# A change to a kernel

A Trainium2 kernel in raw Bass. Each change is traced through the code before it is run; then its result is given, and at the end why.

## The inputs

From the reference program:

~~~python
kernel_name = 'mk_xattn_ffn_d1_seqx_r4_265f0b'
~~~

The reference program's inputs, by name, type and shape:

~~~text
x: float32 [8, 112, 512]
ctx_512: float32 [8, 375, 128]
L0_xattn_Wq: float32 [512, 512]
L0_xattn_Wkv_expand: float32 [1024, 128]
L0_xattn_Wout: float32 [512, 512]
L0_ffn_gate_weight: float32 [8, 512]
L0_ffn_gate_up_weights: float32 [8, 704, 512]
L0_ffn_down_weights: float32 [8, 512, 352]
L0_ffn_shared_gate_up: float32 [1408, 512]
L0_ffn_shared_down: float32 [512, 704]
~~~

## The kernel

This version passes the check below. Parts that the changes do not touch are left out, as marked.

~~~python
import numpy as np
import concourse.bass as bass
from concourse import mybir
from concourse.alu_op_type import AluOpType as ALU
ACT = mybir.ActivationFunctionType
F32 = mybir.dt.float32
U32 = mybir.dt.uint32
I32 = mybir.dt.int32
F32R = mybir.dt.float32r
AX = mybir.AxisListType
P = 128
LN_EPS = 1e-5
MASKED = -3.0e38
class SbufMap:
# ... lines 15 to 21 left out
    def tensor(self, name, shape, dtype=F32):
        return self.inside([self.region(4 * int(np.prod(shape[1:]))), None], name, shape, dtype)
    def inside(self, cursor, name, shape, dtype=F32):
        nbytes = -(-4 * int(np.prod(shape[1:])) // 32) * 32
        t = self.nc.alloc_sbuf_tensor_at(name, shape, dtype, offset=cursor[0])
        cursor[0] += nbytes
        assert cursor[1] is None or cursor[0] <= cursor[1], name
        return t
def build(nc, x, ctxT, wqT, wkvT, woT, gateT, guT, dnT, sguT, sdnT, out):
    NB, SQ, H = x.shape
    L = ctxT.shape[0]
    C = H // P
    HD = 32
    NH = H // HD
    R = P // HD
    E = guT.shape[0]
    F = dnT.shape[1]
    FS = sdnT.shape[0]
    T = NB * SQ
    TOPK = 2
    NT = (TOPK * T + E * (P - 1)) // P
    FK = [(k, min(P, F - k)) for k in range(0, F, P)]
    FSK = [(k, min(P, FS - k)) for k in range(0, FS, P)]
    NJ = len(FSK)
# ... lines 46 to 48 left out
    GU, DN = C * 2 * F, len(FK) * H
    w_exp_at = m.region(4 * E * (GU + DN))
    w_gu = nc.alloc_sbuf_tensor_at("w_gu", [P, E * GU], F32, offset=w_exp_at)
    w_dn = nc.alloc_sbuf_tensor_at("w_dn", [P, E * DN], F32, offset=w_exp_at + 4 * E * GU)
    shared_at = m.region(4 * 2 * (C * 2 * F + len(FK) * H))
    shared_end = m.at
    xres = m.tensor("xres", [SQ, NB, H])
    x2T_at = m.region(4 * C * T)
    ident = m.tensor("ident", [P, P])
    small = [m.at, nc.sbuf_usable_end]
    def loaded_and_split(cursor, name, shape):
        at = cursor[0]
        raw = m.inside(cursor, name, shape)
        lo = nc.alloc_sbuf_tensor_at(name + "_lo", shape, F32R, offset=at)
        return raw, (m.inside(cursor, name + "_hi", shape, F32R), lo)
    w_gate, w_gate2 = loaded_and_split(small, "w_gate", [P, C, E])
    BLK = 4
    NBLK = NB // BLK
    W = BLK * SQ
# ... lines 68 to 78 left out
    lgT = m.inside(small, "lgT", [E, T])
    att = [w_exp_at, shared_at]
    wq_at = att[1] - 2 * 4 * C * H
    w_q, w_q2 = loaded_and_split([wq_at, att[1]], "w_q", [P, C, H])
    w_kv, w_kv2 = loaded_and_split(att, "w_kv", [P, 2 * H])
    w_o, w_o2 = loaded_and_split(att, "w_o", [P, C, H])
    ctx, ctx2 = loaded_and_split(att, "ctx", [P, NB, SQ])
    mask = m.inside(att, "mask", [SQ, C, SQ])
    xn = [m.inside(att, f"xn{i}", [SQ, H]) for i in range(2)]
    xnT = []
    for k, cursor in enumerate((att, [x2T_at, x2T_at + 4 * C * T])):
        xnT.append(tuple(m.inside(cursor, f"xnT{k}_{part}", [P, C, W], F32R) for part in ("hi", "lo")))
    qT = [m.inside(att, f"qT{i}", [P, C, W]) for i in range(NBLK)]
    kT = [m.inside(att, f"kT{i}", [P, C, W]) for i in range(NBLK)]
    v_sb = m.inside(att, "v_sb", [SQ, H])
    score_at = [sg_end, shared_end - 2 * 4 * 2 * H]
    score = [m.inside(score_at, f"score{r}", [SQ, C, SQ]) for r in range(R)]
    prob = [m.inside(att, f"prob{r}", [SQ, C, SQ]) for r in range(R)]
    probT = [m.inside(att, f"probT{r}", [SQ, C, SQ]) for r in range(R)]
    oT = tuple(nc.alloc_sbuf_tensor_at(f"oT_{part}", [P, C, SQ], F32R, offset=at)
               for part, at in (("hi", act0_at), ("lo", act0_at + 4 * W)))
    x2T = (nc.alloc_sbuf_tensor_at("x2T_hi", [P, C, T], F32R, offset=x2T_at),
           nc.alloc_sbuf_tensor_at("x2T_lo", [P, C, T], F32R, offset=wq_at))
    keep = [att[0], wq_at]
    keep_from = keep[0]
    XW = H + 8
    x2n = m.inside(keep, "x2n", [SQ, NB, XW])
    token = x2n[:, :, H:H + 1].bitcast(I32)
    weight = x2n[:, :, H + 1]
    dn_end = [w_exp_at + 4 * (E * GU + (e + 1) * DN) for e in range(E)]
    n_early = sum(end <= keep_from for end in dn_end)
    n_late = sum(end > wq_at for end in dn_end)
    loop = [x2T_at, x2T_at + 4 * C * T]
# ... lines 112 to 123 stand in the diff
    negmax = sb("negmax", [SQ, R, C])
    rowsum = sb("rowsum", [SQ, R, C])
    rrow = sb("rrow", [SQ, R, C])
    bn1, mv1, var1, rstd1 = (sb(n, [SQ, NB, k]) for n, k in (("bn1", 6), ("mv1", 2), ("var1", 1), ("rstd1", 1)))
    bn2, mv2, var2, rstd2 = (sb(n, [SQ, NB, k]) for n, k in (("bn2", 6), ("mv2", 2), ("var2", 1), ("rstd2", 1)))
    minus_half = sb("minus_half", [SQ, 1])
    sb = lambda name, shape, dtype=F32: m.inside(keep, name, shape, dtype)
    tri = sb("tri", [SQ, SQ])
    ones = sb("ones", [SQ, P])
    down8 = sb("down8", [SQ, NB, E])
    below = sb("below", [P, E, E])
    thresh = sb("thresh", [P, E, T // P])
    tile_no = sb("tile_no", [1, NT, E])
    rt = lambda name: sb(name, [SQ, NB, E])
    logit, pexp, prb, eq, cand, oh1, oh2, prb2 = (rt(n) for n in "logit pexp prb eq cand oh1 oh2 prb2".split())
    rv = lambda name: sb(name, [SQ, NB])
    lmax, lsum, lrec, first1, first2 = (rv(n) for n in "lmax lsum lrec first1 first2".split())
    picked = sb("picked", [SQ, NB + 1, E])
    before = sb("before", [SQ, NB + 1, E])
    count = sb("count", [P, E])
    overs = sb("over", [P, E, T // P])
    tiles = sb("tiles", [P, E])
    tilesb = sb("tilesb", [P, E, E])
    base = sb("base", [P, E])
    rank = rt("rank")
    slot = rt("slot")
    slot1 = rt("slot1")
    slot2 = rt("slot2")
# ... lines 152 to 168 stand in the diff
        "ctx_hi ctx_lo wkv_hi wkv_lo wkv_lo2 wq_hi wq_lo wq_lo2 wo_hi wo_lo wg_hi wg_lo wsg_hi wsg_lo wsd_hi wsd_lo "
# ... lines 170 to 182 stand in the diff
            def load_ctx(k):
                at = slice(k * BLK, (k + 1) * BLK)
                sp.dma_start(ctx[:, at, :], ctxT[:, at, 0:SQ]).then_inc(s[f"ctx{k}"], 16)
            load_ctx(0)
            sp.dma_start(xres[:, 0, :], x[0]).then_inc(s["x0"], 16)
            sp.dma_start(w_kv[:, :], wkvT).then_inc(s["wkv"], 16)
            sp.dma_start(xres[:, 1:BLK, :], x[1:BLK].rearrange("b q d -> q b d")).then_inc(s["x0b"], 16)
            sp.dma_start(w_q[:, :, :], wqT.rearrange("(c p) d -> p c d", p=P)).then_inc(s["wq"], 16)
            sp.dma_start(xres[:, BLK:NB, :], x[BLK:NB].rearrange("b q d -> q b d")).then_inc(s["xrest"], 16)
            load_ctx(1)
            sp.dma_start(w_o[:, :, :], woT.rearrange("(c p) d -> p c d", p=P)).then_inc(s["wo"], 16)
            sp.dma_start(w_gate[:, :, :], gateT).then_inc(s["wgate"], 16)
            def load_sg(j):
                k, w = FSK[j]
                for n in range(2):
                    sp.dma_start(w_sg[j % 2][:, :, n * w:(n + 1) * w], sguT[:, :, n * FS + k:n * FS + k + w])\
                        .then_inc(s[f"wsg{j % 2}"], 16)
            def load_sd(j):
                k, w = FSK[j]
                sp.dma_start(w_sd[j % 2][0:w, :], sdnT[k:k + w, :]).then_inc(s[f"wsd{j % 2}"], 16)
            for j in range(2):
                load_sg(j)
                load_sd(j)
# ... lines 206 to 212 stand in the diff
                k2 = F // P * P
                at = w_dn[:, e * DN:(e + 1) * DN].rearrange("p (k d) -> p k d", d=H)
                sp.dma_start(at[:, 0:k2 // P, :],
                             dnT[e, 0:k2, :].rearrange("(k p) d -> p k d", p=P)).then_inc(sem, 16)
                sp.dma_start(at[0:F - k2, k2 // P, :], dnT[e, k2:F, :]).then_inc(sem, 16)
            sp.wait_ge(s["op"], NB)
            def next_sg(j):
                sp.wait_ge(s["sg"], NBLK * (j - 1))
                load_sg(j)
            def next_sd(j):
                sp.wait_ge(s["sdn"], NB * (j - 1))
                load_sd(j)
            def load_x(i):
                sp.dma_start(xs_in[:, 0:H], xs_dram[bass.ds(i * P, P), 0:H]).then_inc(s["xin"], 16)
            for e in range(0, 2):
                load_gu(e, s["we"])
            next_sg(2)
            for e in range(2, 5):
                load_gu(e, s["we"])
            next_sg(3)
            next_sd(2)
            for e in range(5, E):
                load_gu(e, s["we"])
            for e in range(n_early):
                load_dn(e, s["we"])
            next_sg(4)
# ... lines 239 to 245 stand in the diff
            load_x(0)
            for e in range(n_early, E - n_late):
                load_dn(e, s["we"])
            next_sd(5)
            sp.dma_start(dest[:, :, :], xs_dram[:, H:H + 2].bitcast(U32).rearrange("(n p) o -> p n o", p=P),
                         allow_slow_non_contiguous=True).then_inc(s["dest"], 16)
            sp.wait_ge(s["sg"], NBLK * NJ)
            for e in range(E - n_late, E):
                load_dn(e, s["we_late"])
# ... lines 255 to 261 stand in the diff
            start_sum(NB - 1, NB)
            sp.wait_ge(s["Tx"], 2)
            load_x(2)
            sp.wait_ge(s["sres"], NB * NJ)
            start_sum(NB - BLK, NB - 1)
            with sp.Fori(3, NT) as i:
# ... lines 268 to 276 stand in the diff
            def own(ins):
                cnt[0] += 1
                ins.then_inc(s["sel"], 1)
                pool.wait_ge(s["sel"], cnt[0])
            own(pool.memset(ident[:, :], 0.0))
            pool.affine_select(out=ident[:, :], in_=ident[:, :], compare_op=ALU.not_equal, fill=1.0, base=0,
                               pattern=[[-1, P]], channel_multiplier=1).then_inc(s["const"], 1)
            pool.memset(minus_half[:, :], -0.5).then_inc(s["const"], 1)
            pool.memset(no_row[:, :], 0.0).then_inc(s["zt"], 1)
            pool.wait_ge(s["zt"], 1)
            pool.iota(no_row[:, H:H + 1].bitcast(I32), [[0, 1]], base=T, channel_multiplier=1).then_inc(s["zt"], 1)
            own(pool.memset(mask[:, :, :], 0.0))
# ... lines 289 to 291 left out
            def normalised(b):
                r = R - 1
                pool.wait_ge(s["rr"], R * (b + 1))
                pool.tensor_tensor(prob[r][:, :, :], prob[r][:, :, :],
                                   rrow[:, r, :].unsqueeze(2).to_broadcast([SQ, C, SQ]), ALU.mult)\
                    .then_inc(s["prob3"], 1)
            def rstd(n, stats, var, rs, mv, own_sem, done):
                pool.wait_ge(s[stats], n + 1)
                pool.tensor_scalar(var[:, n, :], mv[:, n, 1:2], LN_EPS, 1.0, ALU.add, ALU.mult).then_inc(s[own_sem], 1)
# ... lines 301 to 304 left out
            pool.tensor_tensor(w_kv2[1][:, H:2 * H], w_kv[:, H:2 * H], w_kv2[0][:, H:2 * H].bitcast(F32), ALU.subtract)\
# ... lines 306 to 328 left out
            own(pool.iota(thresh[:, :, :], [[0, E], [P, T // P]], base=0, channel_multiplier=0,
# ... lines 330 to 333 left out
            own(pool.memset(x2n[:, :, H:XW], 0.0))
            pool.iota(token, [[SQ, NB], [0, 1]], base=0, channel_multiplier=1).then_inc(s["tok"], 1)
# ... lines 336 to 341 left out
                rstd(n, "st2", var2, rstd2, mv2, "rs2a", "rs2b")
            pool.wait_ge(s["zero"], 16)
            pool.wait_ge(s["x2n"], NB)
            pool.wait_ge(s["pos"], 2)
            pool.wait_ge(s["tok"], 1)
            def scatter(k, sem):
                for b in range(NB):
                    pool.indirect_dma_start(
                        out=xs_dram[:, :], out_offset=bass.IndirectOffsetOnAxis(ap=slot_i[:, k, b:b + 1], axis=0),
                        in_=x2n[:, b, :], in_offset=None).then_inc(s[sem], 16)
            scatter(0, "scat1")
            pool.wait_ge(s["scat1"], 16 * NB)
# ... lines 354 to 410 stand in the diff
                for c in range(C):
                    ins = pe.transpose(dst[:, c * SQ:(c + 1) * SQ], src[:, c * P:(c + 1) * P], ident[0:SQ, 0:SQ])
                return ins
            def product(dst, terms, start=True, stop=True, first=0, last=None):
                passes = [(a[i], b[j]) for a, b in terms for i, j in ((1, 0), (0, 1), (0, 0))]
                for n, (a, b) in list(enumerate(passes))[first:last]:
                    ins = pe.matmul(dst, a, b, start=start and n == 0, stop=stop and n == len(passes) - 1)
                return ins
            def both(pair, *at):
                return tuple(t[at] for t in pair)
            every = slice(None)
            def t1(n, bank_):
                pe.wait_ge(s["xn"], n + 1)
                transposes(bank_, xn[n % 2]).then_inc(s["T1"], 1)
            def q_proj(k, j, bank_):
                product(bank_[:, 0:W], [(both(w_q2, every, c, slice(j * P, (j + 1) * P)), both(xnT[k], every, c, every))
                                        for c in range(C)]).then_inc(s["Q"], 1)
            def k_proj(k, j, bank_):
                product(bank_[:, 0:W], [(both(w_kv2, every, slice(j * P, (j + 1) * P)),
                                         both(ctx2, every, slice(k * BLK, (k + 1) * BLK), every))]).then_inc(s["K"], 1)
            def v_proj(n):
                product(A[0:SQ, :], [(both(ctx2, every, n, every), both(w_kv2, every, slice(H, 2 * H)))])\
                    .then_inc(s["V"], 1)
            def out_proj(n, first, last):
                pe.wait_ge(s["oT_hi"], n + 1)
                pe.wait_ge(s["oT_lo"], n + 1)
                ins = product(D[0:SQ, :], [(both(oT, every, c, every), both(w_o2, every, c, every))
                                           for c in range(C)], first=first, last=last)
                if last == 3 * C:
                    ins.then_inc(s["op"], 1)
            def t2(n):
                pe.wait_ge(s["x2n"], n + 1)
                for c in range(C):
                    ins = pe.transpose(B[:, c * SQ:(c + 1) * SQ], x2n[:, n, c * P:(c + 1) * P], ident[0:SQ, 0:SQ])
                ins.then_inc(s["T2"], 1)
            def scores(b):
# ... lines 447 to 450 left out
                for r, c in sorted(order) if b == 0 else order:
                    rows = slice(HD * r, HD * (r + 1))
                    ins = pe.matmul(S[r][0:SQ, c * SQ:(c + 1) * SQ], qT[k][rows, c, cols], kT[k][rows, c, cols],
                                    start=True, stop=True)
                    if c == C - 1:
                        ins.then_inc(s["S"], 1)
            def shared_gu(j, t, halves=(0, 1)):
# ... lines 458 to 466 left out
                for h in halves[0:-(-2 * w // P)]:
                    ins = product(dst[h][:, 0:W], [(both(w_sg2[j % 2], every, c, slice(h * P, (h + 1) * P)),
                                                    both(x2T, every, c, cols)) for c in range(C)])
                if halves[-1] == 1:
                    ins.then_inc(s["sg"], 1)
# ... lines 472 to 486 left out
            for what, value in (("wq_hi", 2), ("wq_lo", 1), ("wq_lo2", 1), ("xnT_hi", BLK), ("xnT_lo", BLK)):
                pe.wait_ge(s[what], value)
# ... lines 489 to 514 left out
            for b in range(NB):
# ... lines 516 to 527 left out
                for r in range(R):
# ... lines 529 to 551 left out
                    for c in range(C):
                        ins = pe.transpose((A, B)[r % 2][0:SQ, c * SQ:(c + 1) * SQ], prob[r][:, c, :],
                                           ident[0:SQ, 0:SQ])
                    ins.then_inc(s["PT"], 1)
# ... lines 556 to 558 left out
                for h in range(NH):
# ... lines 560 to 562 left out
                    ins = pe.matmul(CC[HD * r:HD * (r + 1), c * SQ:(c + 1) * SQ], v_sb[:, h * HD:(h + 1) * HD],
                                    probT[r][:, c, :], start=True, stop=True)
                ins.then_inc(s["O"], 1)
# ... lines 566 to 571 left out
            def t_x(i):
                pe.wait_ge(s["xin"], 16 * i + 16)
                for c in range(C):
                    ins = pe.transpose(S[2][:, c * P:(c + 1) * P], xs_in[:, c * P:(c + 1) * P], ident[:, :])
                ins.then_inc(s["Tx"], 1)
            out_bank = (B, CC, D, A)
            def shared_down(j, t):
# ... lines 579 to 583 left out
                for i in range(BLK):
                    n = NB * j + t * BLK + i
                    if n >= BLK:
                        pe.wait_ge(s["sres"], n - BLK + 1)
                    if n == BLK - 1:
                        pe.wait_ge(s["rt"], 1)
                    if n == NB + BLK - 1:
                        pe.wait_ge(s["rk"], 2)
                    product(out_bank[i][0:SQ, :], [(both(act_s2[t], slice(0, w), slice(i * SQ, (i + 1) * SQ)),
                                                    both(w_sd2[j % 2], slice(0, w), every))]).then_inc(s["sdn"], 1)
            def logits(t):
                product((CC, D)[t][0:E, 0:W], [(both(w_gate2, every, c, every), both(x2T, every, c, slice(t * W, (t + 1) * W)))
                                               for c in range(C)]).then_inc(s["lgT"], 1)
# ... lines 597 to 610 left out
            pe.wait_ge(s["lgs"], NBLK)
            for b in range(NB):
                ins = pe.transpose(A[0:SQ, b * E:(b + 1) * E], lgT[:, b * SQ:(b + 1) * SQ], ident[0:E, 0:E])
            ins.then_inc(s["lg"], 1)
# ... lines 615 to 618 left out
            pe.wait_ge(s["trip"], 1)
            pe.wait_ge(s["sres"], NB)
            pe.matmul(A[0:SQ, 0:NB * E], tri[:, :], picked[:, 0:NB, :], start=True, stop=False)
            pe.matmul(A[0:SQ, 0:NB * E], ones[:, 0:SQ], before[:, 0:NB, :], start=False, stop=True).then_inc(s["rank"], 1)
            pe.matmul(A[:, NB * E:(NB + 1) * E], ones[:, :], before[:, NB, :], start=True, stop=True)\
                .then_inc(s["rank"], 1)
# ... lines 625 to 627 left out
            for j in range(3, NJ):
# ... lines 629 to 632 left out
            shared_down(NJ - 1, 0)
            pe.wait_ge(s["sact"], NBLK * NJ)
            t_x(0)
            shared_down(NJ - 1, 1)
            def gate_up(i):
                pe.wait_ge(s["xs_hi"], i + 1)
                pe.wait_ge(s["xs_lo"], i + 1)
                for c in range(C):
                    pe.wait_ge(s["gu_hi"], C * i + c + 1)
                    pe.wait_ge(s["gu_lo"], C * i + c + 1)
                    for n, (x_, w_) in enumerate(((0, 1), (0, 0), (1, 0))):
                        for dst, f0 in ((S[0], 0), (S[1], F)):
# ... lines 645 to 690 stand in the diff
                act.activation(dst, src, ACT.Copy).then_inc(s[sem], 1)
            def as_chunks(b, w=SQ, p=P):
                return b[0:p, 0:C * w].rearrange("p (c q) -> p c q", c=C)
            def hi(dst, src, sem):
                copy_out(dst, src, sem)
            def put_xnT(n, bank_):
                act.wait_ge(s["T1"], n + 1)
                at = n % BLK * SQ
                hi(xnT[n // BLK][0][:, :, at:at + SQ], as_chunks(bank_), "xnT_hi")
            def put_qT(k, j, bank_):
                act.wait_ge(s["Q"], C * k + j + 1)
                copy_out(qT[k][:, j, :], bank_[:, 0:W], "QT")
# ... lines 703 to 705 left out
            def put_v(n):
                act.wait_ge(s["V"], n + 1)
                copy_out(v_sb[:, :], A[0:SQ, :], "Vs")
            def put_x2T(n):
                act.wait_ge(s["T2"], n + 1)
                hi(x2T[0][:, :, n * SQ:(n + 1) * SQ], as_chunks(B), "x2T_hi")
            def sg_hi(j):
                act.wait_ge(s[f"wsg{j % 2}"], 32 * (j // 2 + 1))
                w2 = 2 * FSK[j][1]
                hi(w_sg2[j % 2][0][:, :, 0:w2], w_sg[j % 2][:, :, 0:w2], "wsg_hi")
            def sd_hi(j):
                act.wait_ge(s[f"wsd{j % 2}"], 16 * (j // 2 + 1))
                w = FSK[j][1]
                hi(w_sd2[j % 2][0][0:w, :], w_sd[j % 2][0:w, :], "wsd_hi")
            def exps(b, r):
# ... lines 721 to 723 left out
                for c in range(C):
                    ins = act.activation(prob[r][:, c, :], score[r][:, c, :], ACT.Exp, bias=negmax[:, r, c:c + 1],
                                         accum_out=rowsum[:, r, c:c + 1])
                ins.then_inc(s["exp"], 1)
# ... lines 728 to 788 left out
            def shared_silu(j, t):
                w = FSK[j][1]
                act.wait_ge(s["sg"], NBLK * j + t + 1)
                act.activation(silu_s[t][0:w, :], S[2 * t][0:w, 0:W], ACT.Silu).then_inc(s["ssil"], 1)
            def shared_hi(j, t):
                w = FSK[j][1]
                n = NBLK * j + t
                if j >= 1:
                    act.wait_ge(s["sdn"], NB * (j - 1) + BLK * (t + 1))
                act.wait_ge(s["sact"], n + 1)
                hi(act_s2[t][0][0:w, :], act_s[t][0:w, :], "sact_hi")
            def put_logits(t):
                act.wait_ge(s["lgT"], t + 1)
                copy_out(lgT[:, t * W:(t + 1) * W], (CC, D)[t][0:E, 0:W], "lgs")
# ... lines 803 to 812 left out
            act.wait_ge(s["rt"], 1)
            act.activation(pexp[:, :, :], logit[:, :, :], ACT.Exp).then_inc(s["lexp"], 1)
# ... lines 815 to 818 left out
            sd_hi(2)
            for j in range(2, NJ):
                shared_silu(j, 0)
                shared_hi(j, 0)
                shared_silu(j, 1)
                shared_hi(j, 1)
                if j + 2 < NJ:
                    sg_hi(j + 2)
                if j + 1 < NJ:
                    sd_hi(j + 1)
            def xs_hi(i):
# ... lines 830 to 893 stand in the diff
                dve.bn_stats(bn[:, n, :], xres[:, n, :]).then_inc(s[own_sem], 1)
                dve.wait_ge(s[own_sem], n + 1)
                dve.bn_aggr(mv[:, n, :], bn[:, n, :]).then_inc(s[done], 1)
            def apply(n, dst, mv, rs, ready, done):
                dve.wait_ge(s[ready], n + 1)
                dve.tensor_scalar(dst, xres[:, n, :], mv[:, n, 0:1], rs[:, n, :],
                                  ALU.subtract, ALU.mult).then_inc(s[done], 1)
            def lo(parts, src, hi_sem, value, sem, at):
                dve.wait_ge(s[hi_sem], value)
                hi_, lo_ = (t[at] for t in parts)
                dve.tensor_tensor(lo_, src, hi_.bitcast(F32), ALU.subtract).then_inc(s[sem], 1)
# ... lines 905 to 912 left out
            def xnT_lo(n, bank_):
                at = n % BLK * SQ
                lo(xnT[n // BLK], as_chunks(bank_), "xnT_hi", n + 1, "xnT_lo", (slice(None), slice(None), slice(at, at + SQ)))
            def add_attention(n):
                dve.wait_ge(s["op"], n + 1)
                dve.tensor_tensor(xres[:, n, :], xres[:, n, :], D[0:SQ, :], ALU.add).then_inc(s["x1"], 1)
                dve.wait_ge(s["x1"], n + 1)
                stats(n, bn2, mv2, "bs2", "st2")
            def apply2(n):
                apply(n, x2n[:, n, 0:H], mv2, rstd2, "rs2b", "x2n")
            def x2T_lo(n):
                lo(x2T, as_chunks(B), "x2T_hi", n + 1, "x2T_lo", (slice(None), slice(None), slice(n * SQ, (n + 1) * SQ)))
# ... lines 925 to 930 left out
            def masked(b, r):
                dve.wait_ge(s["S"], R * b + r + 1)
                dve.scalar_tensor_tensor(out=score[r][:, :, :].rearrange("p c k -> p (c k)"),
                                         in0=S[r][0:SQ, 0:C * SQ], scalar=SCALE,
                                         in1=mask[:, :, :].rearrange("p c k -> p (c k)"),
                                         op0=ALU.mult, op1=ALU.add).then_inc(s["ms"], 1)
# ... lines 937 to 948 left out
            whole = slice(None)
# ... lines 950 to 1017 left out
            def shared_act(j, t):
# ... lines 1019 to 1021 left out
                if j >= 1:
                    dve.wait_ge(s["sdn"], NB * (j - 1) + BLK * (t + 1))
                up = S[2 * t + 1][0:w, 0:W] if 2 * w > P else S[2 * t][w:2 * w, 0:W]
                dve.tensor_tensor(act_s[t][0:w, :], up, silu_s[t][0:w, :], ALU.mult).then_inc(s["sact"], 1)
                lo(act_s2[t], act_s[t][0:w, :], "sact_hi", n + 1, "sact_lo", (slice(0, w), whole))
            def add_shared(j, t, banks=range(BLK)):
                for i in banks:
                    b = t * BLK + i
                    dve.wait_ge(s["sdn"], NB * j + b + 1)
                    dve.tensor_tensor(xres[:, b, :], xres[:, b, :], (B, CC, D, A)[i][0:SQ, :], ALU.add)\
                       .then_inc(s["sres"], 1)
            cnt = [0]
            def link(ins):
                cnt[0] += 1
                ins.then_inc(s["rtc"], 1)
                dve.wait_ge(s["rtc"], cnt[0])
# ... lines 1038 to 1049 left out
            dve.wait_ge(s["lg"], 1)
            dve.wait_ge(s["const"], 4)
            dve.wait_ge(s["tok"], 1)
            lg = A[0:SQ, 0:NB * E].rearrange("p (b e) -> p b e", e=E)
            link(dve.tensor_reduce(lmax[:, :], lg, AX.X, ALU.max))
            dve.tensor_tensor(logit[:, :, :], lg, over_e(lmax[:, :]), ALU.subtract).then_inc(s["rt"], 1)
            dve.wait_ge(s["lexp"], 1)
# ... lines 1057 to 1063 left out
            link(dve.tensor_tensor(picked[:, 0:NB, :], oh1[:, :, :], oh2[:, :, :], ALU.add))
            for b in range(NB):
                last = dve.tensor_tensor(before[:, b + 1, :], before[:, b, :], picked[:, b, :], ALU.add)
                if b < NB - 1:
                    link(last)
            last.then_inc(s["trip"], 1)
            add_shared(0, 0)
            shared_act(1, 0)
            add_shared(0, 1)
# ... lines 1073 to 1075 left out
            dve.wait_ge(s["rank"], 2)
            dve.tensor_copy(rank[:, :, :], A[0:SQ, 0:NB * E].rearrange("p (b e) -> p b e", e=E)).then_inc(s["rk"], 1)
            dve.tensor_copy(count[:, :], A[:, NB * E:(NB + 1) * E]).then_inc(s["rk"], 1)
            dve.wait_ge(s["rk"], 2)
            link(dve.tensor_tensor(overs[:, :, :], count[:, :].unsqueeze(2).to_broadcast([P, E, T // P]),
                                   thresh[:, :, :], ALU.is_gt))
            link(dve.tensor_reduce(tiles[:, :], overs[:, :, :], AX.X, ALU.add))
            link(dve.tensor_tensor(tilesb[:, :, :], tiles[:, :].unsqueeze(1).to_broadcast([P, E, E]),
                                   below[:, :, :], ALU.mult))
            link(dve.tensor_reduce(base[:, :], tilesb[:, :, :], AX.X, ALU.add))
            link(dve.scalar_tensor_tensor(out=slot[:, :, :], in0=base[0:SQ, :].unsqueeze(1).to_broadcast([SQ, NB, E]),
                                          scalar=float(P), in1=rank[:, :, :],
                                          op0=ALU.mult, op1=ALU.add))
            link(dve.tensor_tensor(slot1[:, :, :], slot[:, :, :], oh1[:, :, :], ALU.mult))
            link(dve.tensor_tensor(slot2[:, :, :], slot[:, :, :], oh2[:, :, :], ALU.mult))
            with nc.allow_low_precision(reason="slots are whole numbers under 2^24, exact in both types"):
                dve.tensor_reduce(slot_i[:, 0, :], slot1[:, :, :], AX.X, ALU.add).then_inc(s["pos"], 1)
                dve.tensor_reduce(slot_i[:, 1, :], slot2[:, :, :], AX.X, ALU.add).then_inc(s["pos"], 1)
# ... lines 1094 to 1102 stand in the diff
                    add_shared(j - 1, t)
                    shared_act(j, t)
                if j + 2 < NJ:
                    sg_lo(j + 2)
                if j + 1 < NJ:
                    sd_lo(j + 1)
            add_shared(NJ - 1, 0)
# ... lines 1110 to 1158 stand in the diff
    from concourse.bass_utils import run_bass_kernel_spmd
    def by_rows(w):
        t = np.swapaxes(np.asarray(w), -1, -2)
        t = t.reshape(*t.shape[:-2], t.shape[-2] // P, P, t.shape[-1])
        return np.swapaxes(t, -3, -2)
    arrays = {
        "x": x,
        "ctxT": np.asarray(ctx_512).transpose(2, 0, 1),
        "wqT": np.asarray(L0_xattn_Wq).T,
        "wkvT": np.asarray(L0_xattn_Wkv_expand).T,
        "woT": np.asarray(L0_xattn_Wout).T,
        "gateT": by_rows(L0_ffn_gate_weight),
        "guT": by_rows(L0_ffn_gate_up_weights),
        "dnT": np.swapaxes(np.asarray(L0_ffn_down_weights), 1, 2),
        "sguT": by_rows(L0_ffn_shared_gate_up),
        "sdnT": np.asarray(L0_ffn_shared_down).T,
    }
# ... lines 1176 to 1182 stand in the diff
~~~

## The check

Each version is built for the chip and then run in the instruction-level simulator with its race detector on. The run must end, and the outputs must be finite and agree with the reference within bounds. A version can fail by a data race, a semaphore race, a deadlock, NaN or inf, wrong values, a read of memory that it has not written, or a refusal by the build. The simulator fills memory that was never written with NaN and refuses most reads of bytes that still belong to an earlier tile.

## Change 1, to the kernel above

~~~diff
--- before.py
+++ after.py
@@ -112,12 +112,13 @@
     pair = lambda cursor, name, shape: tuple(m.inside(cursor, f"{name}_{part}", shape, F32R) for part in ("hi", "lo"))
     xsT = pair(loop, "xsT", [P, C, P])
     silu_e = m.inside(loop, "silu_e", [P, F])
-    act_e = m.inside(loop, "act_e", [P, len(FK) * P])
-    actT_e = pair(loop, "actT_e", [P, len(FK), P])
+    act_e = m.inside(loop, "act_e", [P, F])
+    actT_split = pair(loop, "actT_split", [P, P])
+    actT_plain = m.inside(loop, "actT_plain", [P, len(FK) - 1, P])
     y_sb = [m.inside(loop, f"y_sb{i}", [P, H]) for i in range(2)]
     parts = [shared_at, shared_end]
     gu2 = pair(parts, "gu", [P, C, 2 * F])
-    dn2 = pair(parts, "dn", [P, len(FK), H])
+    dn2 = pair(parts, "dn", [P, H])
     sb = lambda name, shape, dtype=F32: m.inside(small, name, shape, dtype)
     xs_in = sb("xs_in", [P, XW])
     no_row = xs_in
@@ -152,17 +153,13 @@
     slot_i = m.inside(small, "slot_i", [SQ, TOPK, NB], U32)
     started = sb("started", [1, NT, E])
     eid_f = sb("eid_f", [1, NT])
-    pair_f = sb("pair_f", [1, NT - 1])
     eid = m.inside(small, "eid", [1, NT], I32)
     second_w = m.inside(small, "second_w", [SQ, NB])
     dest = m.inside(small, "dest", [P, NT, 2], U32)
-    dest_i = [m.inside(small, f"dest_i{i}", [P, 2], U32) for i in range(2)]
-    eid2 = m.inside(small, "eid2", [1, NT - 1], I32)
     bank = [nc.alloc_psum_tensor(f"bank{i}", [P, 512], F32) for i in range(8)]
     S = bank[0:4]
     A, B, CC, D = bank[4:8]
     xs_dram = nc.dram_tensor("xs_dram", [NT * P, XW], F32, kind="Internal")
-    sum_dram = nc.dram_tensor("sum_dram", [T + P, H], F32, kind="Internal")
     names = (
         "x0 x0b xrest wq wkv wo wgate ctx0 ctx1 wsg0 wsg1 wsd0 wsd1 we we_late "
         "const zt sel zero "
@@ -170,13 +167,10 @@
         "bs1 st1 rs1a rs1b xn T1 xnT_hi xnT_lo Q QT K KT V Vs "
         "S ms mask exp rr prob prob3 PT probT O oT_hi oT_lo "
         "op x1 bs2 st2 rs2a rs2b x2n T2 x2T_hi x2T_lo "
-        "lgT lgs lg rt rtc lexp trip rank rk pos scat1 w2 scat2 tok ysum0 dest dest_i "
+        "lgT lgs lg rt rtc lexp trip rank rk pos scat1 w2 scat2 tok ysum0 dest "
         "sg ssil sact sact_hi sact_lo sdn sres "
-        "pad pad_act xin Tx xs_hi xs_lo gu_hi gu_lo dn_hi dn_hi2 dn_lo dn_lo2 dn_lo_end eg esil eact Ta aT_hi aT_lo edn ey yst out").split()
+        "xin Tx xs_hi xs_lo gu_hi gu_lo dn_hi dn_lo eg esil eact Ta aT_hi aT_lo aT edn_split edn ey yst").split()
     s = {n: nc.alloc_semaphore(f"s_{n}") for n in names}
-    def wait_alone(eng, sem, value):
-        eng.wait_ge(sem, value)
-        eng.nop(nofuse=True)
     with nc.Block() as block:
         @block.sync
         def _(sp):
@@ -206,7 +200,7 @@
             sp.wait_ge(s["zt"], 2)
             sp.dma_start(xs_dram[:, :].rearrange("(n p) d -> p n d", p=P),
                          no_row[:, :].unsqueeze(1).to_broadcast([P, NT, XW])).then_inc(s["zero"], 16)
-            sp.dma_start(sum_dram[T:T + P, :], no_row[:, 0:H]).then_inc(s["ysum0"], 16)
+            sp.dma_start(out[T:T + P, :], no_row[:, 0:H]).then_inc(s["ysum0"], 16)
             def load_gu(e, sem):
                 sp.dma_start(w_gu[:, e * GU:(e + 1) * GU], guT[e].rearrange("p c f -> p (c f)")).then_inc(sem, 16)
             def load_dn(e, sem):
@@ -239,7 +233,7 @@
             next_sd(3)
             next_sg(5)
             next_sd(4)
-            sp.wait_ge(s["pos"], 4)
+            sp.wait_ge(s["pos"], 3)
             sp.wait_ge(s["scat1"], 16 * NB)
             sp.wait_ge(s["scat2"], 16 * NB)
             sp.wait_ge(s["ysum0"], 16)
@@ -255,7 +249,7 @@
             sp.wait_ge(s["Tx"], 1)
             load_x(1)
             def start_sum(b0, b1):
-                sp.dma_start(sum_dram[b0 * SQ:b1 * SQ, :].rearrange("(b q) d -> q b d", q=SQ), xres[:, b0:b1, :])\
+                sp.dma_start(out[b0 * SQ:b1 * SQ, :].rearrange("(b q) d -> q b d", q=SQ), xres[:, b0:b1, :])\
                     .then_inc(s["ysum0"], 16)
             sp.wait_ge(s["sres"], NB * NJ - BLK + 1)
             start_sum(0, NB - BLK)
@@ -268,9 +262,7 @@
                 sp.wait_ge(s["Tx"], i)
                 load_x(i)
             sp.wait_ge(s["yst"], 16 * NT)
-            sp.dma_start(out.rearrange("b q d -> (b q) d").rearrange("(p n) d -> p (n d)", p=P),
-                         sum_dram[0:T, :].rearrange("(p n) d -> p (n d)", p=P)).then_inc(s["out"], 16)
-            sp.wait_ge(s["out"], 16)
+            sp.wait_ge(s["ysum0"], 16 * 4)
         @block.gpsimd
         def _(pool):
             cnt = [0]
@@ -354,57 +346,15 @@
             pool.tensor_copy(weight, second_w[:, :]).then_inc(s["w2"], 1)
             pool.wait_ge(s["w2"], 1)
             scatter(1, "scat2")
-            def next_dest(i, turn, first=False):
-                if not first:
-                    wait_alone(pool, s["yst"], 16 * (i - 1))
-                pool.tensor_copy(dest_i[turn][:, :], dest[:, bass.ds(i, 1), :]).then_inc(s["dest_i"], 1)
-            def add_y(i, turn, first=False):
-                wait_alone(pool, s["dest_i"], i + 1)
-                wait_alone(pool, s["ey"], i + 1)
-                if first:
-                    pool.wait_ge(s["ysum0"], 16 * 4)
-                else:
-                    wait_alone(pool, s["yst"], 16 * i)
+            pool.wait_ge(s["dest"], 16)
+            pool.wait_ge(s["ysum0"], 16 * 4)
+            for i in range(NT):
+                pool.wait_ge(s["ey"], i + 1)
+                if i >= 1:
+                    pool.wait_ge(s["yst"], 16 * i)
                 pool.indirect_dma_start(
-                    out=sum_dram[:, :], out_offset=bass.IndirectOffsetOnAxis(ap=dest_i[turn][:, 0:1], axis=0),
-                    in_=y_sb[turn][:, :], in_offset=None, compute_op=ALU.add).then_inc(s["yst"], 16)
-            def dn_parts(i, turn, first=False, second=False, third=False):
-                e = pool.value_load(eid[0:1, bass.ds(i, 1)], min_val=0, max_val=E - 1)
-                w = FK[-1][1]
-                last = w_dn[0:w, bass.ds(e * DN + 2 * H, H)]
-                if not first:
-                    next_dest(i - 1, 1 - turn, first=second or third)
-                    pool.wait_ge(s["edn"], len(FK) * i - 1)
-                pool.tensor_copy(dn2[0][0:w, 2, :], last).then_inc(s["dn_hi2"], 1)
-                wait_alone(pool, s["dn_hi2"], i + 1)
-                pool.tensor_tensor(dn2[1][0:w, 2, :], last, dn2[0][0:w, 2, :].bitcast(F32), ALU.subtract)\
-                    .then_inc(s["dn_lo2"], 1)
-                if not first:
-                    add_y(i - 1, 1 - turn, first=second)
-                wait_alone(pool, s["dn_hi"], 2 * (i + 1))
-                pool.tensor_tensor(dn2[1][:, 1, :], w_dn[:, bass.ds(e * DN + H, H)], dn2[0][:, 1, :].bitcast(F32),
-                                   ALU.subtract).then_inc(s["dn_lo2"], 1)
-            assert len(FK) == 3
-            pool.wait_ge(s["pos"], 4)
-            pool.wait_ge(s["we"], 16 * (3 * E - 2 * n_late))
-            pool.wait_ge(s["we_late"], 16 * 2 * n_late)
-            pool.wait_ge(s["sdn"], NB * NJ)
-            rest = FK[-1][1]
-            for t in (dn2[0], dn2[1]):
-                pool.memset(t[rest:P, len(FK) - 1, :].bitcast(F32), 0.0).then_inc(s["pad"], 1)
-            pool.wait_ge(s["pad"], 2)
-            pool.wait_ge(s["dest"], 16)
-            dn_parts(0, 0, first=True)
-            dn_parts(1, 1, second=True)
-            dn_parts(2, 0, third=True)
-            dn_parts(3, 1)
-            with pool.Fori(4, NT - 2, 2) as i:
-                dn_parts(i, 0)
-                dn_parts(i + 1, 1)
-            for i in (NT - 2, NT - 1):
-                next_dest(i, i % 2)
-            for i in (NT - 2, NT - 1):
-                add_y(i, i % 2)
+                    out=out[:, :], out_offset=bass.IndirectOffsetOnAxis(ap=dest[:, i, 0:1], axis=0),
+                    in_=y_sb[i % 2][:, :], in_offset=None, compute_op=ALU.add).then_inc(s["yst"], 16)
         @block.tensor
         def _(pe):
             def transposes(dst, src):
@@ -645,46 +595,48 @@
                             ins = pe.matmul(dst[:, 0:F], xsT[x_][:, c, :], gu2[w_][:, c, f0:f0 + F],
                                             start=c == 0 and n == 0, stop=c == C - 1 and n == 2)
                     ins.then_inc(s["eg"], 1)
-            def down(i, last=False):
+            def expert(i):
+                return pe.value_load(eid[0:1, bass.ds(i, 1)], min_val=0, max_val=E - 1)
+            def down(i, e):
                 pe.wait_ge(s["aT_hi"], i + 1)
                 pe.wait_ge(s["aT_lo"], i + 1)
-                for n, j in enumerate((0, 2, 1)):
-                    if j == 0:
-                        pe.wait_ge(s["dn_hi"], 2 * i + 1)
-                        pe.wait_ge(s["dn_lo"], i + 1)
-                    elif last:
-                        pe.wait_ge(s["dn_lo_end"], n)
-                    else:
-                        pe.wait_ge(s["dn_lo2"], 2 * i + n)
-                    product(A[:, :], [(both(actT_e, every, j, every), both(dn2, every, j, every))],
-                            n == 0, n == 2).then_inc(s["edn"], 1)
+                pe.wait_ge(s["dn_hi"], i + 1)
+                pe.wait_ge(s["dn_lo"], i + 1)
+                product(A[:, :], [(both(actT_split, every, every), both(dn2, every, every))], stop=False).then_inc(s["edn_split"], 1)
+                pe.wait_ge(s["aT"], i + 1)
+                for k, (_, w) in list(enumerate(FK))[1:]:
+                    ins = pe.matmul(A[:, :], actT_plain[0:w, k - 1, :], w_dn[0:w, bass.ds(e * DN + k * H, H)],
+                                    start=False, stop=k == len(FK) - 1)
+                ins.then_inc(s["edn"], 1)
             def t_act(i):
                 pe.wait_ge(s["eact"], i + 1)
-                for j in range(len(FK)):
-                    ins = pe.transpose(S[3][:, j * P:(j + 1) * P], act_e[:, j * P:(j + 1) * P], ident[:, :])
+                for k, (f0, w) in enumerate(FK):
+                    ins = pe.transpose(S[3][0:w, k * P:(k + 1) * P], act_e[:, f0:f0 + w], ident[:, :])
                 ins.then_inc(s["Ta"], 1)
             gate_up(0)
             t_x(1)
             pe.wait_ge(s["sres"], NB * NJ - BLK + 1)
-            pe.wait_ge(s["pad"], 2)
-            pe.wait_ge(s["pad_act"], 1)
             t_act(0)
             gate_up(1)
             t_x(2)
-            down(0)
+            pe.wait_ge(s["pos"], 3)
+            pe.wait_ge(s["we"], 16 * (3 * E - 2 * n_late))
+            pe.wait_ge(s["we_late"], 16 * 2 * n_late)
+            down(0, expert(0))
             t_act(1)
             with pe.Fori(2, NT - 1) as i:
+                e = expert(i - 1)
                 gate_up(i)
                 t_x(i + 1)
                 pe.wait_ge(s["ey"], i - 1)
-                down(i - 1)
+                down(i - 1, e)
                 t_act(i)
             gate_up(NT - 1)
             pe.wait_ge(s["ey"], NT - 2)
-            down(NT - 2)
+            down(NT - 2, expert(NT - 2))
             t_act(NT - 1)
             pe.wait_ge(s["ey"], NT - 1)
-            down(NT - 1, last=True)
+            down(NT - 1, expert(NT - 1))
         @block.scalar
         def _(act):
             def copy_out(dst, src, sem):
@@ -830,64 +782,54 @@
                 act.wait_ge(s["Tx"], i + 1)
                 hi(xsT[0][:, :, :], as_chunks(S[2], w=P), "xs_hi")
             def expert(i):
-                return act.value_load(eid[0:1, bass.ds(i, 1)], min_val=0, max_val=E - 1)
-            def experts(i):
-                both_ = act.value_load(eid2[0:1, bass.ds(i, 1)], min_val=0, max_val=E * E - 1)
-                return both_ % E, both_ // E
+                return act.value_load(eid[0:1, i:i + 1], min_val=0, max_val=E - 1)
             def gu_hi(e, i, c, first=False):
                 if not first:
                     act.wait_ge(s["eg"], C * (i - 1) + c + 1)
                 hi(gu2[0][:, c, :], w_gu[:, bass.ds(e * GU + c * 2 * F, 2 * F)], "gu_hi")
-            def dn_hi(e, i, j, first=False):
-                if not first:
-                    act.wait_ge(s["edn"], len(FK) * (i - 1) + (1, 3)[j])
-                hi(dn2[0][:, j, :], w_dn[:, bass.ds(e * DN + j * H, H)], "dn_hi")
+            def dn_hi(e, i):
+                if i >= 1:
+                    act.wait_ge(s["edn_split"], i)
+                hi(dn2[0][:, :], w_dn[:, bass.ds(e * DN, H)], "dn_hi")
             def silu(i):
                 act.wait_ge(s["eg"], C * (i + 1))
                 act.activation(silu_e[:, :], S[0][:, 0:F], ACT.Silu).then_inc(s["esil"], 1)
-            def put_y(i, turn):
-                act.wait_ge(s["edn"], len(FK) * (i + 1))
-                act.wait_ge(s["dest_i"], i + 1)
-                act.activation(y_sb[turn][:, :], A[:, :], ACT.Copy, scale=dest_i[turn][:, 1:2].bitcast(F32))\
+            def put_y(i):
+                act.wait_ge(s["edn"], i + 1)
+                if i >= 2:
+                    act.wait_ge(s["yst"], 16 * (i - 1))
+                act.activation(y_sb[i % 2][:, :], A[:, :], ACT.Copy, scale=dest[:, i, 1:2].bitcast(F32))\
                     .then_inc(s["ey"], 1)
-            def aT_hi(i):
+            def put_actT(i):
                 act.wait_ge(s["Ta"], i + 1)
-                hi(actT_e[0][:, :, :], S[3][:, 0:len(FK) * P].rearrange("p (k t) -> p k t", t=P), "aT_hi")
-            def step(i, turn, first=False):
-                e, e_next = experts(i)
-                for c in range(C - 1):
-                    gu_hi(e_next, i + 1, c)
-                silu(i)
-                xs_hi(i + 1)
-                gu_hi(e_next, i + 1, C - 1)
-                dn_hi(e, i, 0, first=first)
-                if not first:
-                    put_y(i - 1, 1 - turn)
-                dn_hi(e, i, 1, first=first)
-                aT_hi(i)
-            act.wait_ge(s["pos"], 4)
+                hi(actT_split[0][:, :], S[3][:, 0:P], "aT_hi")
+                w = FK[-1][1]
+                act.activation(actT_plain[:, 0, :], S[3][:, P:2 * P], ACT.Copy)
+                act.activation(actT_plain[0:w, 1, :], S[3][0:w, 2 * P:3 * P], ACT.Copy).then_inc(s["aT"], 1)
+            act.wait_ge(s["pos"], 3)
             act.wait_ge(s["we"], 16 * (3 * E - 2 * n_late))
             xs_hi(0)
+            e = expert(0)
             for c in range(C):
-                gu_hi(expert(0), 0, c, first=True)
+                gu_hi(e, 0, c, first=True)
             act.wait_ge(s["sdn"], NB * NJ)
             act.wait_ge(s["we_late"], 16 * 2 * n_late)
-            step(0, 0, first=True)
-            step(1, 1)
-            assert NT % 2 == 1
-            with act.Fori(2, NT - 2, 2) as i:
-                step(i, 0)
-                step(i + 1, 1)
-            silu(NT - 1)
-            e = expert(NT - 1)
-            dn_hi(e, NT - 1, 0)
-            act.wait_ge(s["edn"], len(FK) * (NT - 2) + 2)
-            w = FK[-1][1]
-            hi(dn2[0][0:w, 2, :], w_dn[0:w, bass.ds(e * DN + 2 * H, H)], "dn_hi")
-            aT_hi(NT - 1)
-            put_y(NT - 2, 1)
-            dn_hi(e, NT - 1, 1)
-            put_y(NT - 1, 0)
+            act.wait_ge(s["dest"], 16)
+            for i in range(NT):
+                if i + 1 < NT:
+                    e_next = expert(i + 1)
+                    for c in range(C - 1):
+                        gu_hi(e_next, i + 1, c)
+                silu(i)
+                if i + 1 < NT:
+                    xs_hi(i + 1)
+                    gu_hi(e_next, i + 1, C - 1)
+                dn_hi(e, i)
+                if i >= 1:
+                    put_y(i - 1)
+                put_actT(i)
+                e = e_next
+            put_y(NT - 1)
         @block.vector
         def _(dve):
             def stats(n, bn, mv, own_sem, done):
@@ -1094,9 +1036,6 @@
             link(dve.tensor_tensor(started[:, :, :], tile_no[:, :, :], base[0:1, :].unsqueeze(1).to_broadcast([1, NT, E]),
                                    ALU.is_ge))
             link(dve.tensor_reduce(eid_f[:, :], started[:, :, :], AX.X, ALU.add))
-            link(dve.scalar_tensor_tensor(out=pair_f[:, :], in0=eid_f[:, 1:NT], scalar=float(E), in1=eid_f[:, 0:NT - 1],
-                                          op0=ALU.mult, op1=ALU.add))
-            dve.tensor_scalar(eid2[:, :], pair_f[:, :], -1.0 - E, None, ALU.add).then_inc(s["pos"], 1)
             dve.tensor_scalar(eid[:, :], eid_f[:, :], -1.0, None, ALU.add).then_inc(s["pos"], 1)
             for j in range(2, NJ):
                 for t in range(NBLK):
@@ -1110,49 +1049,37 @@
             def xs_lo(i):
                 lo(xsT, as_chunks(S[2], P), "xs_hi", i + 1, "xs_lo", (whole, whole, whole))
             def expert(i):
-                return dve.value_load(eid[0:1, bass.ds(i, 1)], min_val=0, max_val=E - 1)
-            def experts(i):
-                both_ = dve.value_load(eid2[0:1, bass.ds(i, 1)], min_val=0, max_val=E * E - 1)
-                return both_ % E, both_ // E
+                return dve.value_load(eid[0:1, i:i + 1], min_val=0, max_val=E - 1)
             def gu_lo(e, i, c):
                 lo(gu2, w_gu[:, bass.ds(e * GU + c * 2 * F, 2 * F)], "gu_hi", C * i + c + 1, "gu_lo", (whole, c, whole))
             def dn_lo(e, i):
-                lo(dn2, w_dn[:, bass.ds(e * DN, H)], "dn_hi", 2 * i + 1, "dn_lo", (whole, 0, whole))
+                lo(dn2, w_dn[:, bass.ds(e * DN, H)], "dn_hi", i + 1, "dn_lo", (whole, whole))
             def expert_act(i):
                 dve.wait_ge(s["esil"], i + 1)
-                dve.tensor_tensor(act_e[:, 0:F], S[1][:, 0:F], silu_e[:, :], ALU.mult).then_inc(s["eact"], 1)
+                dve.tensor_tensor(act_e[:, :], S[1][:, 0:F], silu_e[:, :], ALU.mult).then_inc(s["eact"], 1)
             def aT_lo(i):
-                lo(actT_e, S[3][:, 0:len(FK) * P].rearrange("p (k t) -> p k t", t=P), "aT_hi", i + 1, "aT_lo",
-                   (whole, whole, whole))
-            def step_e(i):
-                e, e_next = experts(i)
-                for c in range(2):
-                    gu_lo(e_next, i + 1, c)
+                lo(actT_split, S[3][:, 0:P], "aT_hi", i + 1, "aT_lo", (whole, whole))
+            xs_lo(0)
+            e = expert(0)
+            for c in range(C - 1):
+                gu_lo(e, 0, c)
+            add_shared(NJ - 1, 1, [BLK - 1])
+            gu_lo(e, 0, C - 1)
+            for i in range(NT):
+                if i + 1 < NT:
+                    e_next = expert(i + 1)
+                    for c in range(2):
+                        gu_lo(e_next, i + 1, c)
                 expert_act(i)
-                xs_lo(i + 1)
-                for c in range(2, C):
-                    gu_lo(e_next, i + 1, c)
+                if i + 1 < NT:
+                    xs_lo(i + 1)
+                    for c in range(2, C):
+                        gu_lo(e_next, i + 1, c)
                 dn_lo(e, i)
                 aT_lo(i)
-            dve.memset(act_e[:, F:len(FK) * P], 0.0).then_inc(s["pad_act"], 1)
-            xs_lo(0)
-            for c in range(C - 1):
-                gu_lo(expert(0), 0, c)
-            add_shared(NJ - 1, 1, [BLK - 1])
-            gu_lo(expert(0), 0, C - 1)
-            step_e(0)
-            add_shared(NJ - 1, 1, range(BLK - 1))
-            with dve.Fori(1, NT - 1) as i:
-                step_e(i)
-            expert_act(NT - 1)
-            e = expert(NT - 1)
-            dn_lo(e, NT - 1)
-            for n, j in ((2, 2), (3, 1)):
-                w = FK[j][1]
-                lo(dn2, w_dn[0:w, bass.ds(e * DN + j * H, H)], "dn_hi", 2 * (NT - 1) + n, "dn_lo_end",
-                   (slice(0, w), j, whole))
-                if j == 2:
-                    aT_lo(NT - 1)
+                if i == 0:
+                    add_shared(NJ - 1, 1, range(BLK - 1))
+                e = e_next
 def kernel(x, ctx_512, L0_xattn_Wq, L0_xattn_Wkv_expand, L0_xattn_Wout, L0_ffn_gate_weight,
            L0_ffn_gate_up_weights, L0_ffn_down_weights, L0_ffn_shared_gate_up, L0_ffn_shared_down):
     import concourse.bacc as bacc
@@ -1176,7 +1103,8 @@
     arrays = {n: np.ascontiguousarray(a) for n, a in arrays.items()}
     nc = bacc.Bacc("TRN2", target_bir_lowering=False, num_devices=1, dynamic_dma_scratch_size=8192)
     args = [nc.dram_tensor(n, a.shape, F32, kind="ExternalInput").ap() for n, a in arrays.items()]
-    out = nc.dram_tensor("out", x.shape, F32, kind="ExternalOutput").ap()
+    tokens, width = x.shape[0] * x.shape[1], x.shape[2]
+    out = nc.dram_tensor("out", [tokens + P, width], F32, kind="ExternalOutput").ap()
     build(nc, *args, out)
     result = run_bass_kernel_spmd(nc, [arrays], core_ids=[0])
-    return result.results[0]["out"]
+    return result.results[0]["out"][0:tokens].reshape(x.shape)
~~~

### Trace

1. Hunks in order.
- SBUF: `act_e` becomes [P,F]; `actT_e` gives way to the pair `actT_split` [P,P] and the F32 `actT_plain` [P,len(FK)-1,P]; `dn2` becomes a [P,H] pair.
- `pair_f`, `dest_i`, `eid2`, `sum_dram` and `wait_alone` are removed; semaphores `aT` and `edn_split` are added, and `pad`, `pad_act`, `dest_i`, `dn_hi2`, `dn_lo2`, `dn_lo_end`, `out` are dropped.
- Sync: the zero rows and `start_sum` write `out`; `pos` wait 4 to 3; the last wait is `ysum0` ≥ 64.
- Pool: `dn_parts` goes; a Python loop scatters `y_sb[i % 2]` into `out`, indexed by `dest`.
- PE: `down` uses the split for chunk 0 and plain matmuls on `w_dn` at a register offset for the rest; `t_act` writes `S[3][0:w]`.
- ACT and DVE: unrolled loops; `put_y` reads `dest`; `put_actT` makes three copies out of `S[3]`.
- Host: `out` is [tokens+P, width] and is sliced.

2. Shapes. `C * w` with 4 chunks and 512-column banks fits H = 512, C = 4; the removed `assert len(FK) == 3` gives three chunks, the last with w = F − 256. The `loop` region had 3+6 blocks of P columns for `act_e` and `actT_e`; it now has under 3, plus 2+2. It shrinks, and so does `dn2`.

3. Is `pos` ≥ 3 right? Increments were two `slot_i` reduces, `eid2` and `eid`, four in all. With `eid2` gone, 3 is the full count, all from DVE. Pool's `pos` ≥ 2 is unchanged. ACT and sync wait for 3 before the expert stage, PE before its first read of `eid`. DVE's own `expert(0)` reads `eid`, written by DVE, with no printed `pos` wait; between them lie DVE waits on `sact_hi` for later DVE results, and the Trainium skill (PSUM) calls the VectorE queue strict FIFO, so those results follow the `eid` write.

4. `S[3]` has three readers now. PE writes it in `t_act(i)` and raises `Ta` to i+1. ACT then runs:
`hi(actT_split[0][:, :], S[3][:, 0:P], "aT_hi")`, which raises `aT_hi` to i+1,
`act.activation(actT_plain[:, 0, :], S[3][:, P:2 * P], ACT.Copy)`,
`act.activation(actT_plain[0:w, 1, :], S[3][0:w, 2 * P:3 * P], ACT.Copy).then_inc(s["aT"], 1)`.
DVE's `aT_lo(i)` is `lo(actT_split, S[3][:, 0:P], "aT_hi", i + 1, ...)`: it waits for `aT_hi` ≥ i+1 only, then reads `S[3][:, 0:P]` on all 128 partitions.

5. Does anything keep that DVE read apart from ACT's second and third copies? In the passing code one ACT instruction read the whole bank range and raised `aT_hi`, so ACT had left the bank before DVE entered. Trip 0 now: DVE has done `dn_lo(e, 0)` after `dn_hi` ≥ 1, and stands at `aT_hi` ≥ 1. The first copy completes; DVE starts on columns 0–127 while ACT starts on columns 128–255 of the same bank, partitions 0–127. DVE's waits before it (`gu_hi`, `esil`, `xs_hi`, `dn_hi`) all come from ACT instructions issued before `put_actT(0)`. DVE never waits on `aT`, and ACT does not wait on `aT_lo` between the copies. Three blocks of 128 fp32 are 1536 bytes, inside one 2 KiB bank. The Trainium skill (PSUM — Partial Sum Buffer) states that two engines on one bank and quadrant collide, a ScalarE read against a VectorE read included, even at disjoint columns. The pair is unordered on every trip: i = 0, a middle i, and NT−1 alike. This is a PSUM bank conflict.

6. PE's rewrite of `S[3]`. `t_act(i+1)` follows `down(i)`, which waits for `aT_hi`, `aT_lo` and `aT` ≥ i+1; all readers are finished. `S[3][0:w, 2P:3P]` is written on 0:w and read on 0:w, so no unwritten partition is touched, and the dropped `pad_act` is not needed as `act_e[:, f0:f0+w]` stays within F.

7. Rewrite of `actT_split` and `actT_plain`. `put_actT(i)` follows `put_y(i-1)`, which waits `edn` ≥ i, raised by the last matmul of `down(i-1)`. For i = 1: `edn` ≥ 1. Matmuls complete in program order, so all reads of trip 0 are done. `aT_lo(i)` inherits this through `aT_hi`.

8. `dn2`. `dn_hi(e, i)` waits `edn_split` ≥ i, the third pass of the product that reads both halves; `dn_lo` waits `dn_hi` ≥ i+1. One increment per trip matches both counts. For i = 0, `act.wait_ge(s["sdn"], NB * NJ)` frees the shared region.

9. Bank A. The group opens with `start` on pass 0, `stop=False`, and ends at k = 2; no other matmul enters A in between. `down(i)` waits `ey` ≥ i before overwriting (loop trip i = 2: `ey` ≥ 1 before `down(1)`). `down(0)` against DVE's `add_shared(NJ-1, 1, [BLK-1])` on A is held by `sres` ≥ NB·NJ − BLK + 1, which is kept. PE waits on `we` and `we_late` before reading `w_dn`.

10. `y_sb` and `out`. `put_y(2)` waits `yst` ≥ 16, the scatter of trip 0 out of `y_sb[0]`. Pool issues scatter i only after `yst` ≥ 16·i, so one DMA is in flight and each count has one meaning. `ysum0` gets four DMAs (zero rows and three `start_sum`), 64 in all; Pool waits for 64. `dest` ≥ 16 is awaited by ACT and Pool. Padding rows carry index T + partition, inside T + P.

11. Deadlock? Pool waits `ysum0` ≥ 64, which needs `sres` = NB·NJ, raised by DVE after `aT_lo(0)`, and sync's `Tx` ≥ 2. `aT_lo(0)` needs `put_actT(0)`, which needs no `yst`. `t_x(1)` precedes it on PE. The first `yst` wait is in `put_y(2)`, after all of that, so the chain resolves.

12. Legality at build. New operands: an fp32 PE moving operand at a register offset inside `Fori`, and NT `value_load` calls unrolled on ACT and DVE, which use registers. The Trainium skill does not say whether either is refused. `allow`-type checks are untouched, and the new copies are PSUM to SBUF on ACT, which is legal. Plain and F32R matmuls share one group, with fp32 accumulation either way.

13. Weighing. The counts, reuse orders and values close in steps 3 and 6–11. A build refusal from step 12 would come first but rests on unknown builder behaviour. The unordered ACT and DVE reads of bank `S[3]` in step 5 are in the printed lines and occur on every trip, first at tile 0. The forecast is a failure by a PSUM bank conflict; a pass would need the detector to ignore read against read.

Verdict before the run: it fails with a data race (chance of passing: 24 in 100).

### Result

The version failed with a data race.

~~~text
PsumBankConflict: PSUM bank conflict (core 0): DVE READ(bank3) and the earlier Activation READ(bank3) both use PSUM bank 3, partitions 0-31, and nothing orders them: the earlier instruction is Activation instruction #268 and engine DVE is only synchronized with Activation instructions through #266.
Prior Instruction I-2977 : ACT Activation out=[dt.float32@actT_plain_124_set+128:[[256, 96], [1, 128]]] in=[dt.float32@bank3_set+256:[[512, 96], [1, 128]], 0, 1, 0] func=ActivationFunctionType.Copy  update:S[s_aT]++1
Current Instruction I-4900 : DVE TensorTensor wait:S[s_aT_hi]>=1 out=[dt.float32r@actT_split_lo_123_set:[[128, 128], [1, 128]]] in=[dt.float32@bank3_set:[[512, 128], [1, 128]], dt.float32@actT_split_hi_122_set:[[128, 128], [1, 128]]] op=AluOpType.subtract  update:S[s_aT_lo]++1
~~~

## Trying a fix

Step 5 found this: Activation #268 is the third copy, raising `aT`, while DVE I-4900 waits only `s_aT_hi` >= 1 and is synchronized through #266. Both read bank3. `aT_lo` must wait for `aT`; every trip shares that function, so one line covers all.

~~~diff
--- before.py
+++ after.py
@@ -1059,4 +1059,5 @@
                 dve.tensor_tensor(act_e[:, :], S[1][:, 0:F], silu_e[:, :], ALU.mult).then_inc(s["eact"], 1)
             def aT_lo(i):
+                dve.wait_ge(s["aT"], i + 1)
                 lo(actT_split, S[3][:, 0:P], "aT_hi", i + 1, "aT_lo", (whole, whole))
             xs_lo(0)
~~~

`aT` rises with ACT's last read of the bank, so DVE enters after all three copies. ACT waits for no DVE result inside `put_actT`, so no cycle forms, and the next `aT` increment needs `Ta`, which follows `down(i)` and `aT_lo`. The counts stay one per trip. The remaining risk is a fault that the early stop hid: `down(0)`, with its register-offset fp32 matmuls, and the scatters into `out` had not been reached. Chance of passing: 86 in 100.

The patched version passed the check.

The run confirms that waiting for `aT` in `aT_lo` closes the bank conflict, and that the simulator finds no second fault in `down` or the scatters behind it; the patched version was not run on a chip. It is a cure with the order that a shared bank needs. It gives up the overlap of DVE's read with ScalarE's second and third copies, and keeps the rest of the change. The `aT_hi` wait inside `lo` is now implied by the `aT` wait.

## Why change 1 failed

The rule that decides the case is in the message and in the Trainium skill, PSUM — Partial Sum Buffer: two engines may not use one bank and quadrant at once, reads and disjoint columns included. In the kernel before the change, one copy read all three chunks and raised `aT_hi`, so ScalarE had left the bank.

A chip would be harmed where the two reads overlap in time: that page reports status 1004 and mostly wrong data for colliding readers (not run on a chip).

The trace in hindsight. The forecast was right. Steps 4 and 5 decided it, and their account of the unordered copies holds. One count is false: step 4 says that `S[3]` has three readers, but the lines it quotes make four reads, three ScalarE copies and DVE's `aT_lo`. Step 11's "first `yst` wait" holds for ScalarE alone, since Pool also waits on `yst` from its trip 1; the chain still resolves. Step 12's doubts are settled for the builder: the patched version built and ran with the register-offset operand and the unrolled `value_load` calls. Step 13's doubt is settled too: the detector counts read against read. Step 2 inferred H = 512. Step 3 argued the `eid` read from DVE's waits on `sact_hi` for later DVE results, carried back to the `eid` write by queue order; the patched version leaves those lines unchanged, which settles nothing about the chip.

To carry over. When one ScalarE evacuation of a PSUM bank is split into several copies, check which copy raises the semaphore that another engine waits on before reading that bank. Unless another wait orders them, the copies after it are unordered against that reader, and where both touch the same quadrant of the bank that is a conflict even at other columns.
